# A change to a kernel

A Trainium2 kernel in raw Bass. Each change is traced through the code before it is run; then its result is given, and at the end why.

## The inputs

From the reference program:

~~~python
kernel_name = 'mk_prb_d1_jaxref_r8_2b400a'
_drawn_inputs = setup_inputs
def setup_inputs(seed: int=0):
    np.random.seed(seed)
    _w = jnp.asarray
    def _L0_attn_setup():
        import jax, jax.numpy as jnp
        import numpy as np
        B, S, D, H, F = (4, 1024, 128, 16, 64)
        DK = D // H
        EPS = 1e-06
        def _heads(x, W, b):
            y = jnp.einsum('bsd,de->bse', x, W) + b
            return y.reshape(x.shape[0], x.shape[1], H, DK).transpose(0, 2, 1, 3)
        key = jax.random.key(seed)
        ks = jax.random.split(key, 6)
        scale = 1.0 / np.sqrt(D)
        x = jax.random.normal(ks[0], (B, S, D), dtype=jnp.float32)
        Wq = jax.random.normal(ks[1], (D, D), dtype=jnp.float32) * scale
        Wk = jax.random.normal(ks[2], (D, D), dtype=jnp.float32) * scale
        Wv = jax.random.normal(ks[3], (D, D), dtype=jnp.float32) * scale
        Wo = jax.random.normal(ks[4], (D, D), dtype=jnp.float32) * scale
        rw = jax.random.normal(ks[5], (H, DK, F), dtype=jnp.float32) / np.sqrt(DK)
        zb = jnp.zeros((D,), dtype=jnp.float32)
        return {'x': x, 'Wq': Wq, 'bq': zb, 'Wk': Wk, 'bk': zb, 'Wv': Wv, 'bv': zb, 'Wo': Wo, 'bo': zb, 'rw': rw}
    _L0_attn_in = _L0_attn_setup()
    def _L0_ffn_setup():
        import jax, jax.numpy as jnp
        import numpy as np
        E, H, I = (8, 128, 512)
        B, S = (4, 256)
        key = jax.random.key(seed)
        k0, k1, k2, k3 = jax.random.split(key, 4)
        s = 0.02
        return {'hidden_states': jax.random.normal(k0, (B, S, H), dtype=jnp.float32), 'w1': jax.random.normal(k1, (E, H, I), dtype=jnp.float32) * s, 'b1': jnp.zeros((E, I), dtype=jnp.float32), 'w2': jax.random.normal(k2, (E, I, H), dtype=jnp.float32) * s, 'b2': jnp.zeros((E, H), dtype=jnp.float32), 'wr': jax.random.normal(k3, (H, E), dtype=jnp.float32) * s, 'br': jnp.zeros((E,), dtype=jnp.float32)}
    _L0_ffn_in = _L0_ffn_setup()
    _d = {'L0_attn_x': _L0_attn_in['x'], 'L0_attn_Wq': _L0_attn_in['Wq'], 'L0_attn_bq': _L0_attn_in['bq'], 'L0_attn_Wk': _L0_attn_in['Wk'], 'L0_attn_bk': _L0_attn_in['bk'], 'L0_attn_Wv': _L0_attn_in['Wv'], 'L0_attn_bv': _L0_attn_in['bv'], 'L0_attn_Wo': _L0_attn_in['Wo'], 'L0_attn_bo': _L0_attn_in['bo'], 'L0_attn_rw': _L0_attn_in['rw'], 'L0_ffn_w1': _L0_ffn_in['w1'], 'L0_ffn_b1': _L0_ffn_in['b1'], 'L0_ffn_w2': _L0_ffn_in['w2'], 'L0_ffn_b2': _L0_ffn_in['b2'], 'L0_ffn_wr': _L0_ffn_in['wr'], 'L0_ffn_br': _L0_ffn_in['br']}
    _x0 = _d['L0_attn_x']
    _d['L0_attn_x'] = jax.random.normal(jax.random.fold_in(jax.random.key(seed), 1), (16, 256, 128), dtype=_x0.dtype)
    del _x0
    return _d
def setup_inputs(seed=0):
    import zlib
    import numpy as np
    out = dict(_drawn_inputs(seed))
    spreads = {'L0_attn_bq': (0.0, 0.8),
     'L0_attn_bk': (0.0, 0.8),
     'L0_attn_bv': (0.0, 0.1),
     'L0_attn_bo': (0.0, 0.1),
     'L0_ffn_b1': (0.0, 0.636),
     'L0_ffn_b2': (0.0, 0.1),
     'L0_ffn_br': (0.0, 0.1)}
    factors = {}
    for name, (base, spread) in spreads.items():
        noise = np.random.default_rng([zlib.crc32(name.encode()), seed]).standard_normal(out[name].shape)
        drawn = base * np.exp(spread * noise) if base else spread * noise
        out[name] = jnp.asarray(drawn.astype(out[name].dtype))
    for name, factor in factors.items():
        out[name] = (out[name] * factor).astype(out[name].dtype)
    return out
~~~

## The kernel

This version passes the check below. Parts that the changes do not touch are left out, as marked.

~~~python
from contextlib import ExitStack
import concourse.bass as bass
from concourse import mybir
F32 = mybir.dt.float32
F32R = mybir.dt.float32r
BF16 = mybir.dt.bfloat16
I32 = mybir.dt.int32
ALU = mybir.AluOpType
ACT = mybir.ActivationFunctionType
AX = mybir.AxisListType
P = 128
D = 128
NBATCH, S = 16, 256
K = S // P
TILES = NBATCH * K
ROWS = NBATCH * S
H, DK, F = 16, 8, 64
G = 4
GH = H // G
GD = GH * DK
NC = H * F // P
HD = D // NC
E, I = 8, 512
IB = I // P
SLOTS = TILES + E - 1
XW = D + 2
CB = 2
CT = CB * K
CN = CB * S
# ... lines 30 to 45 stand in the diff
    ctx = ExitStack()
    with ctx:
        def sb(name, shape, dt):
            return ctx.enter_context(nc.sbuf_tensor(name, shape, dt))
        def sem(name):
# ... lines 51 to 62 stand in the diff
        wo_sb = sb("wo_sb", [P, D], F32)
        bq_col = sb("bq_col", [P, 1], F32)
# ... lines 65 to 71 left out
        ln_eps = sb("ln_eps", [P, 1], F32)
        comp = sb("comp", [P, CW], F32)
# ... lines 74 to 87 stand in the diff
        v_all = sb("v_all", [P, TILES, VW], F32)
        logits = v_all[:, :, D:VW]
        v_ones = [sb(f"v_ones{n}", [P, K, NC, 2 * HD], F32) for n in range(2)]
# ... lines 91 to 98 left out
        o_bias = [sb(f"o_bias{n}", [P, 2], F32) for n in range(2)]
        ka = [sb(f"ka{n}", [P, 2 * S], F32) for n in range(2)]
# ... lines 101 to 107 stand in the diff
        rank_i = sb("rank_i", [P, RT, E], I32)
        rank_w = sb("rank_w", [P, RT, E], F32)
# ... lines 110 to 119 left out
        place_a = sb("place_a", [P, E, TILES], F32)
# ... lines 121 to 126 stand in the diff
        expert_f = sb("expert_f", [P, SLOTS], F32)
        expert_no = sb("expert_no", [P, SLOTS], I32)
# ... lines 129 to 142 stand in the diff
        o_ps_t = ctx.enter_context(nc.psum_tensor("o_bank", [P, 512], F32))
        w_ps_t = ctx.enter_context(nc.psum_tensor("w_bank", [P, 512], F32))
# ... lines 145 to 147 left out
        v_bank = [t[:, 0:K * VW].rearrange("p (k n) -> p k n", k=K) for t in (o_ps_t, w_ps_t)]
        rank_bank = w_ps_t[:, 0:E * TILES].rearrange("p (e t) -> p e t", e=E)
# ... lines 150 to 158 stand in the diff
        eps_ready = sem("eps_ready")
        consts_ready = sem("consts_ready")
        rank_ready = sem("rank_ready")
        mask_ready = sem("mask_ready")
        bits_ready = sem("bits_ready")
# ... lines 164 to 172 stand in the diff
        qk_ps, qk_saved = sem("qk_ps"), sem("qk_saved")
# ... lines 174 to 195 stand in the diff
                eng.wait_ge(s, n)
        block = ctx.enter_context(nc.Block())
        @block.sync
        def _(sp):
# ... lines 200 to 206 left out
            sp.dma_start(wvr_sb[:, 0:D], Wv).then_inc(wts_in, 16)
            sp.dma_start(wvr_sb[:, D:VW], wr).then_inc(wts_in, 16)
            sp.dma_start(bq_col[:, :], bq.rearrange("(p a) -> p a", a=1)).then_inc(wts_in, 16)
            sp.dma_start(bk_col[:, :], bk.rearrange("(p a) -> p a", a=1)).then_inc(wts_in, 16)
            load_x(2)
            sp.wait_ge(vr_parts, 1)
# ... lines 213 to 256 stand in the diff
            def then(ins):
                steps[0] += 1
                ins.then_inc(pool_step, 1)
                pool.wait_ge(pool_step, steps[0])
# ... lines 261 to 265 left out
            def split_rows(c):
                then(pool.tensor_copy(comp_part[0][:, c], comp[:, c]))
                then(pool.tensor_tensor(comp[:, c], comp[:, c], comp_part[0][:, c], ALU.subtract))
                then(pool.tensor_copy(comp_part[1][:, c], comp[:, c]))
                then(pool.tensor_tensor(comp[:, c], comp[:, c], comp_part[1][:, c], ALU.subtract))
                return pool.tensor_copy(comp_part[2][:, c], comp[:, c])
            def normalise(c):
                pool.wait_ge(rstd_ready, c + 1)
                for t in range(c * CT, c * CT + NORM[c]):
                    ins = pool.tensor_scalar(rows_all[:, t, 0:D], x_all[:, t // K, (t % K) * D:(t % K + 1) * D],
# ... lines 276 to 289 stand in the diff
            pool.iota(row_i[:, :], [[0, 1]], base=0, channel_multiplier=1).then_inc(mask_ready, 1)
            then(pool.memset(before[:, :], 1.0))
            pool.affine_select(out=before[:, :], in_=before[:, :], compare_op=ALU.is_gt, fill=0.0, base=0,
                               pattern=[[1, P]], channel_multiplier=-1).then_inc(mask_ready, 1)
            then(pool.memset(keep[:, :, :], 1.0))
            pool.memset(keep[:, :, 0:1], 0.0).then_inc(mask_ready, 1)
            for n in range(2):
                pool.memset(k_feat[n][:, :, P:P + 1], EPS).then_inc(mask_ready, 1)
            for n in range(2):
# ... lines 299 to 315 stand in the diff
                pool.tensor_scalar(o_bias[b % 2][:, :], kv_sum[b % 2][:, :], EPS, den_eps[:, 0:1], ALU.mult, ALU.add) \
                    .then_inc(bias_ready, 1)
            def spread_v(b):
                pool.wait_ge(v_saved, b + 1)
# ... lines 320 to 328 stand in the diff
            for b in range(NBATCH):
# ... lines 330 to 363 stand in the diff
        @block.tensor
        def _(pe):
# ... lines 366 to 456 left out
            def out_project(b):
                pe.wait_ge(ka_ready, b + 3)
                due(pe, r_ready, b)
                for k in range(K):
                    pe.matmul(wo_bank[:, k * D:(k + 1) * D], ones_b[:, :], bias_o, start=True, stop=False)
                    ins = pe.matmul(wo_bank[:, k * D:(k + 1) * D], ka[(b + 3) % 2][:, S + k * P:S + (k + 1) * P], wo_sb[:, :],
                                    start=False, stop=True)
                ins.then_inc(wo_ps, 1)
            pe.wait_ge(rw_in, 16 * H)
            pe.wait_ge(qk_saved, 2 * CHUNKS)
            for i in range(NBATCH):
# ... lines 468 to 479 stand in the diff
                    pe.wait_ge(placed, 2)
# ... lines 481 to 485 left out
                    turn_outputs(i - 2)
# ... lines 487 to 524 stand in the diff
                    pe.wait_ge(y_ready, j - 1)
                pe.matmul(bank, ones_b[:, :], b2_rows[:, bass.ds(e * D, D)], start=True, stop=False)
                for a in range(IB):
                    ins = pe.matmul(bank, hidden_T[u][:, a * P:(a + 1) * P], w2_sb[:, bass.ds(e * IB * D + a * D, D)],
# ... lines 529 to 575 stand in the diff
        def _(act):
# ... lines 577 to 583 stand in the diff
            def deviation(c):
                act.wait_ge(mv_ready, c + 1)
                t = slice(c * CT, (c + 1) * CT)
                act.activation(std[:, t], meanvar[:, t, 1], ACT.Sqrt, bias=ln_eps[:, 0:1]).then_inc(std_ready, 1)
# ... lines 588 to 591 left out
            def save_qk(c, n):
                bank, bias, dst = ((q_bank, bq_col, q_all), (k_bank, bk_col, k_all))[n]
                act.wait_ge(qk_ps, 2 * c + n + 1)
                act.activation(dst[:, c * CN:(c + 1) * CN], bank[c % 2], ACT.Identity, bias=bias[:, 0:1]).then_inc(qk_saved, 1)
            def save_v(c, h):
                act.wait_ge(v_ps, 2 * c + h + 1)
                at = K * (CB * c + h)
                act.activation(v_all[:, at:at + K, :], v_bank[h], ACT.Copy) \
# ... lines 600 to 607 stand in the diff
            save_xnT(0)
# ... lines 609 to 629 left out
            def save_outputs(b):
# ... lines 631 to 634 left out
                for par in range(2):
                    act.activation(pk[s][:, par, :], o_bank[:, par * S:(par + 1) * S], ACT.Identity,
                                   bias=o_bias[s][:, par:par + 1]).then_inc(pk_ready, 1)
            def save_turned(i):
                lo = 0 if i <= NBATCH else S
                hi = 2 * S if i >= 3 else S
                act.wait_ge(turn_ps, i)
# ... lines 642 to 648 stand in the diff
                    act.wait_ge(gate_in, 1)
                    act.activation(gate_e[:, :], gate_d[:, :], ACT.Exp).then_inc(gate_exp, 1)
                if i >= 2:
                    save_outputs(i - 2)
# ... lines 653 to 686 stand in the diff
                for t in range(c * CT, (c + 1) * CT):
                    ins = dve.bn_stats(stats[:, t, :], x_all[:, t // K, (t % K) * D:(t % K + 1) * D])
                ins.then_inc(stats_ready, 1)
                dve.wait_ge(stats_ready, c + 1)
                for t in range(c * CT, (c + 1) * CT):
                    ins = dve.bn_aggr(meanvar[:, t, :], stats[:, t, :])
# ... lines 693 to 698 left out
            def then(ins):
                steps[0] += 1
                ins.then_inc(route, 1)
                dve.wait_ge(route, steps[0])
# ... lines 703 to 716 left out
            def normalise(c):
                dve.wait_ge(rstd_ready, c + 1)
                for t in range(c * CT + NORM[c], (c + 1) * CT):
                    ins = dve.tensor_scalar(rows_all[:, t, 0:D], x_all[:, t // K, (t % K) * D:(t % K + 1) * D],
                                            meanvar[:, t, 0:1], rstd[:, t:t + 1], ALU.subtract, ALU.mult)
                ins.then_inc(xn_dve, 1)
            for c in range(3):
# ... lines 724 to 730 stand in the diff
                    row_stats(c + 3)
# ... lines 732 to 739 left out
            dve.tensor_tensor(gate_d[:, :], top8[:, :, 1], top8[:, :, 0], ALU.subtract).then_inc(gate_in, 1)
            dve.wait_ge(mask_ready, 1)
            then(dve.tensor_scalar(bit_i[:, 0:1], row_i[:, :], 3, 1, ALU.arith_shift_right, ALU.bitwise_and))
            then(dve.tensor_scalar(bit_i[:, 1:2], row_i[:, :], 4, 1, ALU.arith_shift_right, ALU.bitwise_and))
            then(dve.tensor_copy(bit_f[:, :], bit_i[:, :]))
            then(dve.tensor_copy(head_mask[:, F:P], strided(bit_f[:, 0:1], [(0, F)])))
# ... lines 746 to 752 stand in the diff
                then(dve.tensor_tensor_scan(tiles_upto[:, :], ones_f[:, 0:E], tiles_f[:, :], 0.0, ALU.mult, ALU.add))
                then(dve.tensor_tensor(first_slot[:, :], tiles_upto[:, :], tiles_f[:, :], ALU.subtract))
                then(dve.tensor_scalar(first_slot[:, :], first_slot[:, :], float(P), None, ALU.mult))
            def place_rows():
                then(dve.tensor_tensor(place_a[:, :, :], rank_bank, strided(first_slot[:, 0:1], [(1, E), (0, TILES)]),
# ... lines 758 to 764 stand in the diff
            def name_experts():
                then(dve.tensor_tensor(passed[:, :, :], strided(slot_no[:, 0:1], [(1, SLOTS), (0, E)]),
                                       strided(tiles_upto[:, 0:1], [(0, SLOTS), (1, E)]), ALU.is_ge))
                then(dve.tensor_reduce(expert_f[:, :], passed[:, :, :], AX.X, ALU.add))
                dve.tensor_scalar(expert_no[:, :], expert_f[:, :], float(E - 1), None, ALU.min).then_inc(placed, 1)
# ... lines 770 to 775 left out
            def q_relu(b):
                s = b % 2
                dve.wait_ge(qf_ps, b + 1)
                due(dve, o_ps, b - 1)
                dve.tensor_scalar(q_feat[s][:, NC // 2:NC, :].rearrange("p c n -> p (c n)"), feat[1][:, :],
# ... lines 781 to 788 stand in the diff
                dve.reciprocal(inv_den[:, :].rearrange("p (c h) -> p c h", h=2),
                               strided(o_bank[:, HD:HD + 1], [(2 * HD, K * NC), (DK, 2)])).then_inc(inv_ready, 1)
# ... lines 791 to 795 left out
            def mask_kv(b):
# ... lines 797 to 800 left out
                for par in range(2):
                    dve.scalar_tensor_tensor(out=kv_T[s][:, par, :], in0=kv_bank[:, par, 0:P],
# ... lines 803 to 809 stand in the diff
                    residual(i - 4)
# ... lines 811 to 816 left out
                if i == 1:
# ... lines 818 to 873 stand in the diff
def kernel(L0_attn_x, L0_attn_Wq, L0_attn_bq, L0_attn_Wk, L0_attn_bk, L0_attn_Wv, L0_attn_bv, L0_attn_Wo, L0_attn_bo,
# ... lines 875 to 890 left out
~~~

## The check

Each version is built for the chip and then run in the instruction-level simulator with its race detector on. The run must end, and the outputs must be finite and agree with the reference within bounds. A version can fail by a data race, a semaphore race, a deadlock, NaN or inf, wrong values, a read of memory that it has not written, or a refusal by the build. The simulator fills memory that was never written with NaN and refuses most reads of bytes that still belong to an earlier tile.

## Change 1, to the kernel above

~~~diff
--- before.py
+++ after.py
@@ -30,16 +30,24 @@
 CHUNKS = NBATCH // CB
 VW = D + E
 RT = 8
+MERGED = 11
+LATE = NBATCH - MERGED
+AHEAD = 8
 SLOT_RING = 10
-RES_RING = 6
 Y_RING = 8
-RING = 3
+W1_RING = 4
+X_RING = 4
+H_RING = 4
+HID = 3
+REGS = 3
 EARLY = 4
+EARLY_X = {1: range(K * MERGED, K * MERGED + 3), 2: range(K * MERGED + 3, K * MERGED + 6), 3: range(K * MERGED + 6, TILES)}
 NORM = [2] + [3] * (CHUNKS - 1)
-COMP = I * E // P
 COMP2 = D * E // P
 BP = (2 * D + E) // E
-CW = COMP + COMP2 + E
+CW = COMP2 + E
+RW = 2 * XW
+WX = I + IB
 LN_EPS = 1e-5
 EPS = 1e-6
 def build(nc, x, Wq, bq, Wk, bk, Wv, bv, Wo, bo, rw, w1, b1, w2, b2, wr, br, out):
@@ -51,12 +59,13 @@
             return ctx.enter_context(nc.semaphore(name))
         def strided(ap, dims):
             return bass.AP(ap.tensor, ap.offset, [list(ap.ap[0])] + [list(d) for d in dims])
-        sorted_x = nc.dram_tensor("sorted_x", [SLOTS * P, XW], F32, kind="Internal").ap()
-        resid = nc.dram_tensor("resid", [ROWS, D], F32, kind="Internal").ap()
+        sorted_r = nc.dram_tensor("sorted_r", [SLOTS * P, RW], F32, kind="Internal").ap()
+        w1x = nc.dram_tensor("w1x", [E * P, WX], F32, kind="Internal").ap()
+        halves = sorted_r.rearrange("q (h w) -> (q h) w", h=2)
         ident = sb("ident", [P, P], F32)
         before = sb("before", [P, P], BF16)
         ones_b = sb("ones_b", [P, P], BF16)
-        ones_f = sb("ones_f", [P, XW], F32)
+        ones_f = sb("ones_f", [P, RW], F32)
         wq_sb = sb("wq_sb", [P, D], F32)
         wk_sb = sb("wk_sb", [P, D], F32)
         wvr_sb = sb("wvr_sb", [P, VW], F32)
@@ -74,14 +83,12 @@
         comp_part = [sb(f"comp_part{n}", [P, CW], BF16) for n in range(3)]
         bias_vro = sb("bias_vro", [P, VW + D], BF16)
         bias_vr, bias_o = bias_vro[:, 0:VW], bias_vro[:, VW:VW + D]
-        b1_rows = sb("b1_rows", [P, E * I], BF16)
         b2_rows = sb("b2_rows", [P, E * D], BF16)
-        w1_hi = sb("w1_hi", [P, E * I], F32R)
-        w1_lo = sb("w1_lo", [P, E * I], F32R)
-        stage = [sb(f"stage{n}", [P, 2 * I], F32) for n in range(2)]
+        b1_in = sb("b1_in", [E * IB, P], F32)
+        b1_T = sb("b1_T", [P, E * IB], F32)
+        w2_sb = sb("w2_sb", [P, E * IB * D], F32)
         x_all = sb("x_all", [P, NBATCH, K * D], F32)
-        rows_all = sb("rows_all", [P, TILES, XW], F32)
-        w2_sb = rows_all[:, :, :].rearrange("p t w -> p (t w)")[:, 0:E * IB * D]
+        rows_all = sb("rows_all", [P, TILES, RW], F32)
         xnT = [sb(f"xnT{n}", [P, CN], F32) for n in range(2)]
         q_all = sb("q_all", [P, NBATCH * S], F32)
         k_all = sb("k_all", [P, NBATCH * S], F32)
@@ -101,7 +108,6 @@
         pk = [sb(f"pk{n}", [P, 2, S], F32) for n in range(2)]
         inv_den = sb("inv_den", [P, K * H], F32)
         attn_tok = [sb(f"attn_tok{n}", [P, K, D], F32) for n in range(2)]
-        res = [sb(f"res{n}", [P, K * D], F32) for n in range(2)]
         warm = sb("warm", [P, 1], F32)
         top8 = sb("top8", [P, TILES, E], F32)
         is_top = sb("is_top", [P, RT, E], F32)
@@ -121,6 +127,8 @@
         place_b = sb("place_b", [P, E, TILES], F32)
         place_f = sb("place_f", [P, TILES], F32)
         place_i = sb("place_i", [P, TILES], I32)
+        place_x = sb("place_x", [P, TILES], I32)
+        place_r = sb("place_r", [P, TILES], I32)
         slot_no_i = sb("slot_no_i", [P, SLOTS], I32)
         slot_no = sb("slot_no", [P, SLOTS], F32)
         passed = sb("passed", [P, SLOTS, E], F32)
@@ -129,14 +137,11 @@
         gate_d = sb("gate_d", [P, TILES], F32)
         gate_e = sb("gate_e", [P, TILES], F32)
         gate_s = sb("gate_s", [P, TILES], F32)
-        slot_rows = [xnT[u // 3][:, (u % 3) * XW:(u % 3 + 1) * XW] if u < 6 else sb(f"slot_rows{u}", [P, XW], F32)
-                     for u in range(SLOT_RING)]
-        res_slot = [k_all[:, u * D:(u + 1) * D] for u in range(RES_RING)]
-        xsT_hi = [sb(f"xsT_hi{u}", [P, P], F32R) for u in range(RING)]
-        xsT_lo = [sb(f"xsT_lo{u}", [P, P], F32R) for u in range(RING)]
-        hidden = [q_all[:, u * I:(u + 1) * I] for u in range(RING)]
-        hidden_T = [q_all[:, (RING + u) * I:(RING + u + 1) * I] for u in range(RING)]
-        y_sb = [k_all[:, (RES_RING + u) * D:(RES_RING + u + 1) * D] for u in range(Y_RING)]
+        slot_rows = [sb(f"slot_rows{u}", [P, RW], F32) for u in range(SLOT_RING)]
+        w1_slot = [sb(f"w1_slot{u}", [P, WX], F32) for u in range(W1_RING)]
+        xsT = [sb(f"xsT{u}", [P, P], F32) for u in range(X_RING)]
+        hidden_T = [q_all[:, u * I:(u + 1) * I] for u in range(H_RING)]
+        y_sb = [k_all[:, u * D:(u + 1) * D] for u in range(Y_RING)]
         feat = [ctx.enter_context(nc.psum_tensor(f"feat{n}", [P, 1024], F32)) for n in range(2)]
         kv_ps_t = ctx.enter_context(nc.psum_tensor("kv_bank", [P, 512], F32))
         kt_ps_t = ctx.enter_context(nc.psum_tensor("kt_bank", [P, 512], F32))
@@ -150,9 +155,9 @@
         count_bank = w_ps_t[:, E * TILES:E * TILES + E]
         kv_bank = kv_ps_t[:, 0:2 * (P + 1)].rearrange("p (a n) -> p a n", a=2)
         o_bank, kt_bank, wo_bank = o_ps_t[:, :], kt_ps_t[:, :], w_ps_t[:, 0:K * D]
-        hid_bank = [feat[0][:, 0:I], feat[0][:, I:2 * I]]
-        hidT_bank = [feat[1][:, 0:I], feat[1][:, I:2 * I]]
-        xsT_bank = kv_ps_t[:, 0:P]
+        b1_bank = w_ps_t[:, 512 - E * IB:512]
+        hid_bank = [feat[0][:, 0:I], feat[0][:, I:2 * I], feat[1][:, 0:I]]
+        xsT_bank = [kv_ps_t[:, 0:P], feat[1][:, I:I + P]]
         y_bank = [o_ps_t[:, 0:D], kt_ps_t[:, 0:D]]
         zeroed = sem("zeroed")
         ones_made = sem("ones_made")
@@ -164,9 +169,9 @@
         pool_step = sem("pool_step")
         x_in = [sem(f"x_in{c}") for c in range(CHUNKS)]
         wts_in, wo_in, vr_in, b_in, rw_in = sem("wts_in"), sem("wo_in"), sem("vr_in"), sem("b_in"), sem("rw_in")
-        vr_parts, b_parts, vro_in, b12_in = sem("vr_parts"), sem("b_parts"), sem("vro_in"), sem("b12_in")
-        stage_in = [sem(f"stage_in{n}") for n in range(4)]
-        w1_ready, w2_in, filled = sem("w1_ready"), sem("w2_in"), sem("filled")
+        vr_parts, b_parts, vro_in, b2_in = sem("vr_parts"), sem("b_parts"), sem("vro_in"), sem("b2_in")
+        b1_loaded, b1_ready, w1x_in = sem("b1_loaded"), sem("b1_ready"), sem("w1x_in")
+        w2_in, filled = sem("w2_in"), sem("filled")
         stats_ready, mv_ready, std_ready, rstd_ready = sem("stats_ready"), sem("mv_ready"), sem("std_ready"), sem("rstd_ready")
         xn_ready, xn_dve = sem("xn_ready"), sem("xn_dve")
         xnT_ps, xnT_ready = sem("xnT_ps"), sem("xnT_ready")
@@ -174,22 +179,22 @@
         v_ps, v_saved = sem("v_ps"), sem("v_saved")
         v_spread = sem("v_spread")
         route, spread = sem("route"), sem("spread")
-        counted, gate_in, gate_exp, placed, scattered = sem("counted"), sem("gate_in"), sem("gate_exp"), sem("placed"), sem("scattered")
+        counted, gate_in, gate_exp, placed = sem("counted"), sem("gate_in"), sem("gate_exp"), sem("placed")
+        x_moved, r_moved = sem("x_moved"), sem("r_moved")
         kf_ps, qf_ps, kv_ps, turn_ps = sem("kf_ps"), sem("qf_ps"), sem("kv_ps"), sem("turn_ps")
         o_ps, pkT_ps, wo_ps = sem("o_ps"), sem("pkT_ps"), sem("wo_ps")
         k_act, k_dve, q_act, q_dve = sem("k_act"), sem("k_dve"), sem("q_act"), sem("q_dve")
         kv_ready, bias_ready, ka_ready, pk_ready = sem("kv_ready"), sem("bias_ready"), sem("ka_ready"), sem("pk_ready")
         inv_ready, tok_ready = sem("inv_ready"), sem("tok_ready")
-        r_ready, r_stored = sem("r_ready"), [sem(f"r_stored{n}") for n in range(2)]
+        r_ready = sem("r_ready")
         slot_in = [sem(f"slot_in{u}") for u in range(SLOT_RING)]
-        res_in = [sem(f"res_in{u}") for u in range(RES_RING)]
-        xsT_ps, xs_hi, xs_lo = sem("xsT_ps"), sem("xs_hi"), sem("xs_lo")
+        r_in = [sem(f"r_in{u}") for u in range(AHEAD)]
+        w1_in = [sem(f"w1_in{u}") for u in range(W1_RING)]
+        xsT_ps, xsT_ready = sem("xsT_ps"), sem("xsT_ready")
         hid_ps, hid_ready = sem("hid_ps"), sem("hid_ready")
-        hidT_ps, hidT_ready = sem("hidT_ps"), sem("hidT_ready")
         y_ps, y_gated, y_ready = sem("y_ps"), sem("y_gated"), sem("y_ready")
         y_out = [sem(f"y_out{u}") for u in range(Y_RING)]
         x_b = x.rearrange("b (p k) d -> b p (k d)", k=K)
-        res_b = resid.rearrange("(b p k) d -> b p (k d)", p=P, k=K)
         out_rows = out.rearrange("b s d -> (b s) d")
         def due(eng, s, n):
             if n > 0:
@@ -213,44 +218,59 @@
             sp.wait_ge(zeroed, 3)
             for n in range(3):
                 sp.dma_start(bias_vro[n:n + 1, :].rearrange("a (p e) -> a p e", e=E),
-                             comp_part[n][0:BP, COMP + COMP2:CW]).then_inc(vro_in, 16)
+                             comp_part[n][0:BP, COMP2:CW]).then_inc(vro_in, 16)
             for c in range(3, CHUNKS):
                 load_x(c)
             for h in range(H):
                 sp.dma_start(rw_bd[h * DK:(h + 1) * DK, (h % GH) * F:(h % GH + 1) * F], rw[h]).then_inc(rw_in, 16)
-            sp.wait_ge(zeroed, 5)
+            sp.wait_ge(ones_made, 1)
+            sp.dma_start(sorted_r.rearrange("(j p) w -> p j w", p=P),
+                         strided(ones_f[:, :], [(0, SLOTS), (1, RW)])).then_inc(filled, 16)
+            sp.dma_start(w1x[:, 0:I], w1.rearrange("e p n -> (e p) n")).then_inc(w1x_in, 16)
+            sp.dma_start(w2_sb[:, :].rearrange("p (e a d) -> p e a d", e=E, a=IB),
+                         w2.rearrange("e (a p) d -> p e a d", p=P)).then_inc(w2_in, 16)
+            sp.wait_ge(zeroed, 4)
             sp.wait_ge(b_parts, 1)
             for n in range(3):
-                sp.dma_start(b1_rows[n:n + 1, :].rearrange("a (p e) -> a p e", e=COMP),
-                             comp_part[n][:, 0:COMP]).then_inc(b12_in, 16)
                 sp.dma_start(b2_rows[n:n + 1, :].rearrange("a (p e) -> a p e", e=COMP2),
-                             comp_part[n][:, COMP:COMP + COMP2]).then_inc(b12_in, 16)
-            sp.wait_ge(ones_made, 1)
-            sp.dma_start(sorted_x.rearrange("(j p) w -> p j w", p=P),
-                         strided(ones_f[:, :], [(0, SLOTS), (1, XW)])).then_inc(filled, 16)
-            for n in range(2):
-                sp.dma_start(stage[n][:, :].rearrange("p (e n) -> p e n", e=2),
-                             w1[2 * n:2 * n + 2].rearrange("e p n -> p e n")).then_inc(stage_in[n], 16)
-            def store_res(b):
-                sp.wait_ge(r_ready, b + 1)
-                sp.dma_start(res_b[b], res[b % 2][:, :]).then_inc(r_stored[b % 2], 16)
+                             comp_part[n][:, 0:COMP2]).then_inc(b2_in, 16)
+            sp.wait_ge(b1_ready, 1)
+            sp.dma_start(w1x[:, I:WX].rearrange("(e p) a -> p e a", p=P),
+                         b1_T[:, :].rearrange("p (e a) -> p e a", a=IB)).then_inc(w1x_in, 16)
+            w1_reg = [sp.alloc_register(f"w1_of{n}") for n in range(2)]
+            def load_w1(j):
+                sp.reg_load(w1_reg[j % 2], expert_no[0:1, j:j + 1])
+                e = sp.snap(w1_reg[j % 2], min_val=0, max_val=E - 1)
+                due(sp, hid_ps, j - W1_RING + 1)
+                due(sp, hid_ready, IB * (j - W1_RING + 1))
+                sp.dma_start(w1_slot[j % W1_RING][:, :], w1x[bass.ds(e * P, P), :]).then_inc(w1_in[j % W1_RING], 16)
+            def load_x_part(j):
+                sp.dma_start(slot_rows[j][:, 0:XW], sorted_r[j * P:(j + 1) * P, 0:XW]).then_inc(slot_in[j], 16)
+            def load_r_part(j):
+                sp.dma_start(slot_rows[j][:, XW:RW], sorted_r[j * P:(j + 1) * P, XW:RW]).then_inc(r_in[j], 16)
             def load_slot(j):
                 u = j % SLOT_RING
                 due(sp, y_out[(j - SLOT_RING) % Y_RING], 16 * ((j - SLOT_RING) // Y_RING + 1))
-                sp.dma_start(slot_rows[u][:, :], sorted_x[j * P:(j + 1) * P, :]).then_inc(slot_in[u], 16)
-            for b in range(NBATCH - 8):
-                store_res(b)
-            sp.wait_ge(scattered, 16 * TILES)
-            for j in range(2):
-                load_slot(j)
-            sp.dma_start(w2_sb.rearrange("p (e a d) -> p e a d", e=E, a=IB),
-                         w2.rearrange("e (a p) d -> p e a d", p=P)).then_inc(w2_in, 16)
-            for j in range(2, SLOT_RING):
-                load_slot(j)
-            for b in range(NBATCH - 8, NBATCH):
-                store_res(b)
-            for j in range(SLOT_RING, SLOTS):
-                load_slot(j)
+                sp.dma_start(slot_rows[u][:, :], sorted_r[j * P:(j + 1) * P, :]).then_inc(slot_in[u], 16)
+            sp.wait_ge(w1x_in, 32)
+            sp.wait_ge(placed, 3)
+            for j in range(W1_RING):
+                load_w1(j)
+            sp.wait_ge(x_moved, 16 * TILES)
+            for j in range(AHEAD):
+                load_x_part(j)
+            sp.wait_ge(r_moved, 16 * LATE * K)
+            for j in range(AHEAD):
+                load_r_part(j)
+                if j < 4:
+                    load_w1(j + W1_RING)
+            for j in range(AHEAD, SLOTS):
+                load_w1(j)
+                if j == AHEAD:
+                    load_slot(j)
+                    load_slot(j + 1)
+                if j + 2 < SLOTS:
+                    load_slot(j + 2)
         @block.gpsimd
         def _(pool):
             steps = [0]
@@ -276,14 +296,14 @@
                                              meanvar[:, t, 0:1], rstd[:, t:t + 1], ALU.subtract, ALU.mult)
                 ins.then_inc(xn_ready, 1)
             pool.wait_ge(vr_in, 16 * 3)
-            split_rows(slice(COMP + COMP2, CW)).then_inc(vr_parts, 1)
+            split_rows(slice(COMP2, CW)).then_inc(vr_parts, 1)
             normalise(0)
             then(pool.iota(rank_i[:, :, :], [[0, RT], [-1, E]], base=E, channel_multiplier=0))
             pool.tensor_copy(rank_w[:, :, :], rank_i[:, :, :]).then_inc(rank_ready, 1)
             for c in range(1, 4):
                 normalise(c)
-            pool.wait_ge(b_in, 16 * 2)
-            split_rows(slice(0, COMP + COMP2)).then_inc(b_parts, 1)
+            pool.wait_ge(b_in, 16)
+            split_rows(slice(0, COMP2)).then_inc(b_parts, 1)
             pool.memset(ones_f[:, :], 1.0).then_inc(ones_made, 1)
             for c in range(4, CHUNKS):
                 normalise(c)
@@ -299,17 +319,9 @@
                 pool.memset(v_ones[n][:, :, :, HD:2 * HD], 1.0).then_inc(mask_ready, 1)
             then(pool.iota(slot_no_i[:, :], [[1, SLOTS]], base=0, channel_multiplier=0))
             pool.tensor_copy(slot_no[:, :], slot_no_i[:, :]).then_inc(mask_ready, 1)
+            pool.memset(rows_all[:, :, XW + D:RW], 0.0).then_inc(mask_ready, 1)
             pool.iota(rows_all[:, :, D + 1:XW].bitcast(I32), [[K * P, NBATCH], [1, K]], base=0, channel_multiplier=K) \
                 .then_inc(mask_ready, 1)
-            def split_w1(n):
-                c = slice(n * 2 * I, (n + 1) * 2 * I)
-                pool.wait_ge(stage_in[n], 16)
-                then(pool.tensor_copy(w1_hi[:, c], stage[n % 2][:, :]))
-                pool.tensor_tensor(w1_lo[:, c], stage[n % 2][:, :], w1_hi[:, c], ALU.subtract).then_inc(w1_ready, 1)
-                if n < 2:
-                    pool.wait_ge(w1_ready, n + 1)
-                    pool.dma_start(stage[n][:, :].rearrange("p (e n) -> p e n", e=2),
-                                   w1[2 * n + 4:2 * n + 6].rearrange("e p n -> p e n")).then_inc(stage_in[n + 2], 16)
             def out_bias(b):
                 pool.wait_ge(kv_ready, 2 * (b + 1))
                 due(pool, pk_ready, 2 * (b - 1))
@@ -320,9 +332,15 @@
                 due(pool, kv_ps, b - 1)
                 pool.tensor_copy(v_ones[b % 2][:, :, :, 0:HD],
                                  v_all[:, K * b:K * (b + 1), 0:D].rearrange("p k (c d) -> p k c d", d=HD)).then_inc(v_spread, 1)
-            def scatter(t):
-                pool.indirect_dma_start(sorted_x, bass.IndirectOffsetOnAxis(ap=place_i[:, t:t + 1], axis=0),
-                                        rows_all[:, t, :], None).then_inc(scattered, 16)
+            def move_x(t):
+                pool.indirect_dma_start(halves, bass.IndirectOffsetOnAxis(ap=place_x[:, t:t + 1], axis=0),
+                                        rows_all[:, t, 0:XW], None).then_inc(x_moved, 16)
+            def move_r(t):
+                pool.indirect_dma_start(halves, bass.IndirectOffsetOnAxis(ap=place_r[:, t:t + 1], axis=0),
+                                        rows_all[:, t, XW:RW], None).then_inc(r_moved, 16)
+            def move_both(t):
+                pool.indirect_dma_start(sorted_r, bass.IndirectOffsetOnAxis(ap=place_i[:, t:t + 1], axis=0),
+                                        rows_all[:, t, :], None).then_inc(x_moved, 16)
             pool.wait_ge(bits_ready, 1)
             for b in range(2):
                 spread_v(b)
@@ -330,34 +348,30 @@
                 out_bias(b)
                 if b + 2 < NBATCH:
                     spread_v(b + 2)
-                if b == 2:
+                if b == 1:
                     pool.wait_ge(placed, 2)
                     pool.wait_ge(filled, 16)
-                    pool.wait_ge(mask_ready, 9)
-                if 2 <= b < 10:
-                    for t in range(4 * (b - 2), 4 * (b - 1)):
-                        scatter(t)
-                if 10 <= b < 14:
-                    split_w1(b - 10)
-            def fetch_res(j):
-                pool.wait_ge(slot_in[j % SLOT_RING], 16 * (j // SLOT_RING + 1))
-                due(pool, y_ready, j - RES_RING + 1)
-                pool.indirect_dma_start(res_slot[j % RES_RING], None, resid,
-                                        bass.IndirectOffsetOnAxis(ap=slot_rows[j % SLOT_RING][:, D + 1:XW].bitcast(I32), axis=0),
-                                        bounds_check=ROWS - 1, oob_is_err=False).then_inc(res_in[j % RES_RING], 16)
+                    pool.wait_ge(mask_ready, 10)
+                if 1 <= b < 4:
+                    for n, t in enumerate(EARLY_X[b]):
+                        if n < 2:
+                            pool.wait_ge((kf_ps, qf_ps)[n], b + 2)
+                        move_x(t)
+                if 4 <= b < 4 + MERGED:
+                    pool.wait_ge(r_ready, b - 3)
+                    for k in range(K):
+                        pool.wait_ge((kf_ps, qf_ps)[k], b + 2)
+                        move_both(K * (b - 4) + k)
+            for b in range(MERGED, NBATCH):
+                pool.wait_ge(r_ready, b + 1)
+                for k in range(K):
+                    move_r(K * b + k)
             def put(j):
                 pool.wait_ge(y_ready, j + 1)
                 pool.indirect_dma_start(out_rows, bass.IndirectOffsetOnAxis(ap=slot_rows[j % SLOT_RING][:, D + 1:XW].bitcast(I32), axis=0),
                                         y_sb[j % Y_RING], None, bounds_check=ROWS - 1, oob_is_err=False) \
                     .then_inc(y_out[j % Y_RING], 16)
-            for n in range(2):
-                pool.wait_ge(r_stored[n], 16 * NBATCH // 2)
-            AHEAD = 4
-            for j in range(AHEAD):
-                fetch_res(j)
             for j in range(SLOTS):
-                if j + AHEAD < SLOTS:
-                    fetch_res(j + AHEAD)
                 put(j)
             for u in range(Y_RING):
                 pool.wait_ge(y_out[u], 16 * ((SLOTS - 1 - u) // Y_RING + 1))
@@ -468,12 +482,14 @@
                 k_features(i)
                 if i == 0:
                     pe.wait_ge(spread, 2)
-                    pe.wait_ge(mask_ready, 9)
+                    pe.wait_ge(mask_ready, 10)
                     pe.wait_ge(v_saved, 2 * CHUNKS)
                     pe.matmul(rank_bank, before[:, :], onehot[:, :, :], start=True, stop=False)
                     pe.matmul(rank_bank, ones_b[:, :], earlier[:, :, :], start=False, stop=True)
                     pe.matmul(count_bank, ones_b[:, :], strided(upto[:, 0, TILES - 1:TILES], [(TILES, E)]),
                               start=True, stop=True).then_inc(counted, 1)
+                    pe.wait_ge(b1_loaded, 16)
+                    pe.transpose(b1_bank, b1_in[:, :], ident[0:E * IB, 0:E * IB]).then_inc(counted, 1)
                 if i >= 2:
                     outputs(i - 2)
                 if i == 4:
@@ -487,38 +503,28 @@
                 if i >= 1:
                     turn(i)
                 key_values(i)
-            expert_reg = [pe.alloc_register(f"expert{n}") for n in range(RING)]
+            expert_reg = [pe.alloc_register(f"expert{n}") for n in range(REGS)]
             def read_expert(j):
-                pe.reg_load(expert_reg[j % RING], expert_no[0:1, j:j + 1])
+                pe.reg_load(expert_reg[j % REGS], expert_no[0:1, j:j + 1])
             def expert_in(j):
-                return pe.snap(expert_reg[j % RING], min_val=0, max_val=E - 1)
+                return pe.snap(expert_reg[j % REGS], min_val=0, max_val=E - 1)
             def turn_slot(j):
                 pe.wait_ge(slot_in[j % SLOT_RING], 16 * (j // SLOT_RING + 1))
-                due(pe, xs_hi, j)
-                due(pe, xs_lo, j)
-                pe.transpose(xsT_bank, slot_rows[j % SLOT_RING][:, 0:D], ident[:, :]).then_inc(xsT_ps, 1)
+                due(pe, xsT_ready, j - 1)
+                pe.transpose(xsT_bank[j % 2], slot_rows[j % SLOT_RING][:, 0:D], ident[:, :]).then_inc(xsT_ps, 1)
             def up(j):
-                u, bank = j % RING, hid_bank[j % 2]
+                bank = hid_bank[j % HID]
+                pe.wait_ge(w1_in[j % W1_RING], 16 * (j // W1_RING + 1))
+                pe.wait_ge(xsT_ready, j + 1)
+                due(pe, hid_ready, IB * (j - HID + 1))
+                for a in range(IB):
+                    ins = pe.matmul(bank[:, a * P:(a + 1) * P], w1_slot[j % W1_RING][:, a * P:(a + 1) * P], xsT[j % X_RING][:, :],
+                                    start=True, stop=True)
+                ins.then_inc(hid_ps, 1)
+            def down(j):
+                u, bank = j % H_RING, y_bank[j % 2]
                 e = expert_in(j)
-                pe.wait_ge(xs_hi, j + 1)
-                pe.wait_ge(xs_lo, j + 1)
-                due(pe, hid_ready, j - 1)
-                w = bass.ds(e * I, I)
-                pe.matmul(bank, ones_b[:, :], b1_rows[:, w], start=True, stop=False)
-                pe.matmul(bank, xsT_hi[u][:, :], w1_hi[:, w], start=False, stop=False)
-                pe.matmul(bank, xsT_hi[u][:, :], w1_lo[:, w], start=False, stop=False)
-                pe.matmul(bank, xsT_lo[u][:, :], w1_hi[:, w], start=False, stop=True).then_inc(hid_ps, 1)
-            def turn_hidden(j):
-                u = j % RING
-                pe.wait_ge(hid_ready, j + 1)
-                due(pe, hidT_ready, j - 1)
-                for a in range(IB):
-                    ins = pe.transpose(hidT_bank[j % 2][:, a * P:(a + 1) * P], hidden[u][:, a * P:(a + 1) * P], ident[:, :])
-                ins.then_inc(hidT_ps, 1)
-            def down(j):
-                u, bank = j % RING, y_bank[j % 2]
-                e = expert_in(j)
-                pe.wait_ge(hidT_ready, j + 1)
+                pe.wait_ge(hid_ready, IB * (j + 1))
                 if j - 2 < EARLY:
                     due(pe, y_gated, j - 1)
                 else:
@@ -529,47 +535,41 @@
                                     start=False, stop=(a == IB - 1))
                 ins.then_inc(y_ps, 1)
             pe.wait_ge(placed, 3)
-            pe.wait_ge(w1_ready, 4)
-            pe.wait_ge(b12_in, 16 * 6)
+            pe.wait_ge(b2_in, 16 * 3)
+            pe.wait_ge(w2_in, 16)
             outputs(14)
             pe.wait_ge(kv_ready, 2 * NBATCH)
-            read_expert(0)
             turn_slot(0)
             out_project(12)
             pe.wait_ge(q_act, NBATCH)
             pe.wait_ge(q_dve, NBATCH)
+            turn_slot(1)
             up(0)
             turn_outputs(14)
             turn(16)
             outputs(15)
-            read_expert(1)
-            turn_slot(1)
+            up(1)
             out_project(13)
-            up(1)
-            turn_hidden(0)
+            turn_slot(2)
             turn_outputs(15)
             turn(17)
             out_project(14)
-            read_expert(2)
-            turn_slot(2)
             up(2)
-            turn_hidden(1)
+            turn_slot(3)
+            read_expert(0)
             turn(18)
-            pe.wait_ge(w2_in, 16)
             down(0)
+            read_expert(1)
+            turn_slot(4)
             out_project(15)
-            read_expert(3)
-            turn_slot(3)
             pe.wait_ge(ka_ready, 18)
             for j in range(3, SLOTS):
                 up(j)
-                if j + 1 < SLOTS:
-                    turn_slot(j + 1)
-                turn_hidden(j - 1)
+                read_expert(j - 1)
+                if j + 2 < SLOTS:
+                    turn_slot(j + 2)
                 down(j - 2)
-                if j + 1 < SLOTS:
-                    read_expert(j + 1)
-            turn_hidden(SLOTS - 1)
+            read_expert(SLOTS - 1)
             down(SLOTS - 2)
             down(SLOTS - 1)
         @block.scalar
@@ -577,7 +577,7 @@
             act.wait_ge(eps_ready, 1)
             act.activation(warm[:, :], ln_eps[:, :], ACT.Sqrt)
             act.wait_ge(zeroed, 2)
-            vr = comp[:, COMP + COMP2:CW]
+            vr = comp[:, COMP2:CW]
             act.dma_start(vr[0:D // E, :], bv.rearrange("(a n) -> a n", n=E)).then_inc(vr_in, 16)
             act.dma_start(vr[D // E:D // E + 1, :], br.rearrange("(a n) -> a n", n=E)).then_inc(vr_in, 16)
             act.dma_start(vr[D // E + 1:BP, :], bo.rearrange("(a n) -> a n", n=E)).then_inc(vr_in, 16)
@@ -600,8 +600,8 @@
                     .then_inc(v_saved, 1)
             deviation(0)
             deviation(1)
-            act.dma_start(comp[:, 0:COMP], b1.rearrange("e (a n) -> (e a) n", n=COMP)).then_inc(b_in, 16)
-            act.dma_start(comp[:, COMP:COMP + COMP2], b2.rearrange("e (a n) -> (e a) n", n=COMP2)).then_inc(b_in, 16)
+            act.dma_start(b1_in[:, :], b1.rearrange("e (a n) -> (e a) n", n=P)).then_inc(b1_loaded, 16)
+            act.dma_start(comp[:, 0:COMP2], b2.rearrange("e (a n) -> (e a) n", n=COMP2)).then_inc(b_in, 16)
             act.dma_start(wo_sb[:, :], Wo).then_inc(wo_in, 16)
             deviation(2)
             act.wait_ge(wts_in, 16 * 6)
@@ -642,7 +642,7 @@
                 due(act, o_ps, i - 2)
                 due(act, wo_ps, i - 4)
                 act.activation(ka[i % 2][:, lo:hi], kt_bank[:, lo:hi], ACT.Copy).then_inc(ka_ready, 1)
-            act.wait_ge(mask_ready, 9)
+            act.wait_ge(mask_ready, 10)
             for i in range(NBATCH):
                 k_relu(i)
                 if i == 0:
@@ -653,34 +653,26 @@
                 q_relu(i)
                 if i >= 1:
                     save_turned(i)
-            def slot_hi(j):
-                act.wait_ge(xsT_ps, j + 1)
-                due(act, hid_ps, j - RING + 1)
-                act.activation(xsT_hi[j % RING][:, :], xsT_bank, ACT.Copy).then_inc(xs_hi, 1)
             def gelu(j):
                 act.wait_ge(hid_ps, j + 1)
-                due(act, hidT_ps, j - RING + 1)
-                act.activation(hidden[j % RING], hid_bank[j % 2], ACT.Gelu).then_inc(hid_ready, 1)
+                due(act, y_ps, j - H_RING + 1)
+                for a in range(IB):
+                    act.activation(hidden_T[j % H_RING][:, a * P:(a + 1) * P], hid_bank[j % HID][:, a * P:(a + 1) * P], ACT.Gelu,
+                                   bias=w1_slot[j % W1_RING][:, I + a:I + a + 1]).then_inc(hid_ready, 1)
             save_outputs(14)
-            slot_hi(0)
             gelu(0)
             save_turned(16)
             save_outputs(15)
-            slot_hi(1)
             gelu(1)
             save_turned(17)
-            slot_hi(2)
             gelu(2)
             save_turned(18)
-            slot_hi(3)
             for j in range(3, SLOTS):
                 gelu(j)
-                if j + 1 < SLOTS:
-                    slot_hi(j + 1)
         @block.vector
         def _(dve):
             dve.memset(rw_bd[:, :], 0.0).then_inc(zeroed, 1)
-            dve.memset(comp[:, COMP + COMP2:CW], 0.0).then_inc(zeroed, 1)
+            dve.memset(comp[:, COMP2:CW], 0.0).then_inc(zeroed, 1)
             dve.memset(bias_vro[:, :].bitcast(F32), 0.0).then_inc(zeroed, 1)
             def row_stats(c):
                 dve.wait_ge(x_in[c], 16)
@@ -724,7 +716,6 @@
                 row_stats(c)
                 row_scale(c)
                 normalise(c)
-            dve.memset(b1_rows[:, :].bitcast(F32), 0.0).then_inc(zeroed, 1)
             dve.memset(b2_rows[:, :].bitcast(F32), 0.0).then_inc(zeroed, 1)
             for c in range(CHUNKS):
                 if c + 3 < CHUNKS:
@@ -746,7 +737,8 @@
             then(dve.tensor_scalar(head_mask[:, 0:F], head_mask[:, F:P], -1.0, 1.0, ALU.mult, ALU.add))
             dve.tensor_scalar(den_eps[:, :], bit_f[:, 1:2], EPS, None, ALU.mult).then_inc(bits_ready, 1)
             def count_slots():
-                dve.wait_ge(counted, 1)
+                dve.wait_ge(counted, 2)
+                dve.tensor_copy(b1_T[:, :], b1_bank).then_inc(b1_ready, 1)
                 then(dve.tensor_scalar(cnt_i[:, :], count_bank, float(P - 1), None, ALU.add))
                 then(dve.tensor_scalar(tiles_i[:, :], cnt_i[:, :], 7, None, ALU.arith_shift_right))
                 then(dve.tensor_copy(tiles_f[:, :], tiles_i[:, :]))
@@ -758,7 +750,9 @@
                                        ALU.add))
                 then(dve.tensor_tensor(place_b[:, :, :], place_a[:, :, :], onehot[:, :, :], ALU.mult))
                 then(dve.tensor_reduce(place_f[:, :], place_b[:, :, :].rearrange("p e t -> p t e"), AX.X, ALU.add))
-                dve.tensor_copy(place_i[:, :], place_f[:, :]).then_inc(placed, 1)
+                then(dve.tensor_copy(place_i[:, :], place_f[:, :]))
+                then(dve.tensor_tensor(place_x[:, :], place_i[:, :], place_i[:, :], ALU.add))
+                dve.tensor_scalar(place_r[:, :], place_x[:, :], 1, None, ALU.add).then_inc(placed, 1)
                 dve.wait_ge(gate_exp, 1)
                 then(dve.tensor_scalar(gate_s[:, :], gate_e[:, :], 1.0, None, ALU.add))
                 dve.reciprocal(rows_all[:, :, D], gate_s[:, :]).then_inc(placed, 1)
@@ -781,8 +775,8 @@
                                   0.0, None, ALU.max).then_inc(q_dve, 1)
             def residual(b):
                 dve.wait_ge(wo_ps, b + 1)
-                due(dve, r_stored[b % 2], 16 * (b // 2))
-                dve.tensor_tensor(res[b % 2][:, :], wo_bank, x_all[:, b, :], ALU.add).then_inc(r_ready, 1)
+                dve.tensor_tensor(rows_all[:, K * b:K * (b + 1), XW:XW + D], wo_bank.rearrange("p (k d) -> p k d", k=K),
+                                  x_all[:, b, :].rearrange("p (k d) -> p k d", k=K), ALU.add).then_inc(r_ready, 1)
             def token_rows(b):
                 s = b % 2
                 dve.wait_ge(pkT_ps, b + 1)
@@ -803,7 +797,7 @@
                                              scalar=kv_bank[:, par, P:P + 1], in1=head_mask[:, :],
                                              op0=ALU.add, op1=ALU.mult,
                                              accum_out=kv_sum[s][:, par:par + 1]).then_inc(kv_ready, 1)
-            dve.wait_ge(mask_ready, 9)
+            dve.wait_ge(mask_ready, 10)
             for i in range(NBATCH):
                 k_relu(i)
                 if i >= 4:
@@ -818,56 +812,49 @@
                     place_rows()
                 if i == 2:
                     name_experts()
-            def slot_lo(j):
-                u = j % RING
-                dve.wait_ge(xs_hi, j + 1)
-                due(dve, hid_ps, j - RING + 1)
-                dve.tensor_tensor(xsT_lo[u][:, :], xsT_bank, xsT_hi[u][:, :].bitcast(F32), ALU.subtract).then_inc(xs_lo, 1)
-            def save_hidT(j):
-                dve.wait_ge(hidT_ps, j + 1)
-                due(dve, y_ps, j - RING + 1)
-                dve.tensor_copy(hidden_T[j % RING], hidT_bank[j % 2]).then_inc(hidT_ready, 1)
+            def save_xsT(j):
+                dve.wait_ge(xsT_ps, j + 1)
+                due(dve, hid_ps, j - X_RING + 1)
+                dve.tensor_copy(xsT[j % X_RING][:, :], xsT_bank[j % 2]).then_inc(xsT_ready, 1)
             def gate_y(j):
                 dve.wait_ge(y_ps, j + 1)
                 dve.tensor_scalar(y_sb[j % Y_RING], y_bank[j % 2], slot_rows[j % SLOT_RING][:, D:D + 1], None,
                                   ALU.mult).then_inc(y_gated, 1)
             def add_res(j):
                 dve.wait_ge(y_gated, j + 1)
-                dve.wait_ge(res_in[j % RES_RING], 16 * (j // RES_RING + 1))
-                dve.tensor_tensor(y_sb[j % Y_RING], y_sb[j % Y_RING], res_slot[j % RES_RING], ALU.add) \
+                dve.wait_ge(r_in[j], 16)
+                dve.tensor_tensor(y_sb[j % Y_RING], y_sb[j % Y_RING], slot_rows[j % SLOT_RING][:, XW:XW + D], ALU.add) \
                     .then_inc(y_ready, 1)
             def finish_y(j):
                 dve.wait_ge(y_ps, j + 1)
-                dve.wait_ge(res_in[j % RES_RING], 16 * (j // RES_RING + 1))
+                if j < AHEAD:
+                    dve.wait_ge(r_in[j], 16)
                 due(dve, y_out[j % Y_RING], 16 * (j // Y_RING))
                 dve.scalar_tensor_tensor(out=y_sb[j % Y_RING], in0=y_bank[j % 2],
-                                         scalar=slot_rows[j % SLOT_RING][:, D:D + 1], in1=res_slot[j % RES_RING],
+                                         scalar=slot_rows[j % SLOT_RING][:, D:D + 1], in1=slot_rows[j % SLOT_RING][:, XW:XW + D],
                                          op0=ALU.mult, op1=ALU.add).then_inc(y_ready, 1)
+            save_xsT(0)
             residual(12)
-            slot_lo(0)
+            save_xsT(1)
             token_rows(14)
             residual(13)
-            slot_lo(1)
-            save_hidT(0)
+            save_xsT(2)
             token_rows(15)
             residual(14)
-            slot_lo(2)
-            save_hidT(1)
+            save_xsT(3)
             gate_y(0)
+            save_xsT(4)
             residual(15)
-            slot_lo(3)
             for j in range(3, SLOTS):
-                save_hidT(j - 1)
+                if j + 2 < SLOTS:
+                    save_xsT(j + 2)
                 if j - 2 < EARLY:
                     gate_y(j - 2)
                 else:
                     finish_y(j - 2)
-                if j + 1 < SLOTS:
-                    slot_lo(j + 1)
                 if j == EARLY + 1:
                     for n in range(EARLY):
                         add_res(n)
-            save_hidT(SLOTS - 1)
             finish_y(SLOTS - 2)
             finish_y(SLOTS - 1)
 _NAMES = ["x", "Wq", "bq", "Wk", "bk", "Wv", "bv", "Wo", "bo", "rw", "w1", "b1", "w2", "b2", "wr", "br"]
~~~

### Trace

1. The diff in order.
   - Constants: `MERGED=11`, `LATE=5`, `AHEAD=8`, rings, `RW=260`, `WX=516`; `COMP` goes.
   - DRAM: `sorted_r`, its view `halves`, and `w1x` replace `sorted_x` and `resid`.
   - SBUF: `b1_rows`, `w1_hi/lo`, `stage`, `res` go. `b1_in`, `b1_T`, own `w2_sb`, wider `rows_all`, `place_x/r`, `slot_rows`, `w1_slot`, `xsT` come.
   - PSUM: `b1_bank`, three `hid_bank`, two `xsT_bank`.
   - Semaphores: `x_moved`, `r_moved`, `r_in`, `w1_in`, `xsT_ready` and others.
   - SP: fill, weight and slot loads rewritten. Pool: three kinds of scatter. PE: b1 transpose, transposed up-projection. ACT: gelu with bias. DVE: `b1_T`, `place_x/r`, `residual` into `rows_all`, the tail.

2. Space. Per partition about 8 KiB (`b1_rows`), 32 KiB (`w1_hi/lo`), 8 KiB (`stage`) and 2 KiB (`res`) go. About 16 KiB (`w2_sb`), 16.25 KiB (`rows_all`), 8.1 KiB each for `w1_slot` and extra `slot_rows` come. The total does not grow. Semaphores: 18 old ones removed (4+1+1+2+6+2+2), 18 new (3+2+8+4+1), and `b12_in` is renamed.

3. Counts. `zeroed` now has rw_bd, comp, bias_vro, b2_rows: 4, and SP waits 4. `mask_ready`: row_i, before, keep, two k_feat, two v_ones, slot_no, the new memset, iota: 10, and all four full waits say 10. `b_in` has one DMA, wait 16. `b2_in` has three, wait 48. `placed` still gets one from `place_r`, one from the reciprocal, one from `name_experts`.

4. Bias b1. `b1_in` is [32,128], row e*4+a; the transpose with `ident[0:32,0:32]` gives [128,32] in columns 480:512 of w_bank. rank_bank holds 0:256 and count_bank 256:264, so columns do not meet. Could DVE read that bank while PE transposes? `dve.wait_ge(counted, 2)` covers both increments. The transpose clears bits only, and later out_project waits `placed` 2, which follows the copy. `w1x[e*128+p, I+a]` receives b1[e, a*128+p], which matches the gelu bias column `I+a`.

5. `rows_all` bytes before a read: 0:D by normalise, D by the reciprocal, D+1 by iota, XW:XW+D by `residual`, the last two by memset. Is any moved unwritten? `move_x` uses 0:XW after `placed` 2 and `mask_ready` 10. `move_both` for batch b-4 waits `r_ready` b-3. `move_r` for b waits `r_ready` b+1. Closed. The fill is 1.0, so an empty slot's row number is 1065353216 and `bounds_check` drops it.

6. Scatter counts. EARLY_X has tiles 22-24, 25-27, 28-31: ten. `move_both` runs b=4..14, tiles 0..21. Together 32, matching `16 * TILES`. `move_r` does tiles 22..31: 160, matching `16 * LATE * K`. `halves` has row length 130 and offset 0: index 2*place is the x half, plus 1 the residual half. Largest index under 9984 is exact in fp32. `place_i` and `place_x` go through `then`, so the chain is ordered.

7. Do SP reads race the scatters? `load_x_part` waits all x_moved, while some `move_r` may still be in flight. These write columns 130:260 and the load reads 0:130 of each row: disjoint bytes. `load_r_part` and `load_slot` follow both waits. The fill is awaited by `pool.wait_ge(filled, 16)` before the first scatter.

8. Pool pacing waits. At b=14 the wait is kf_ps or qf_ps >= 16, the last feature count. Pool has by then issued `out_bias(14)` and `spread_v(15)`? `spread_v(b+2)` at b=13 is index 15, so key_values up to 15 is supplied. At b=1, `spread_v(3)` precedes `placed` 2, and DVE reaches it at i=1. `r_ready` b-3 comes from DVE at i=b. The exact placement of q_features in PE's loop is left out; nothing printed there needs Pool beyond what is issued.

9. Tail, first trips. PE: turn_slot(0), out_project(12), turn_slot(1), up(0). DVE: save_xsT(0), residual(12), save_xsT(1), token_rows(14), residual(13), save_xsT(2), token_rows(15). ACT: gelu(0), save_turned(16), save_outputs(15), gelu(1), save_turned(17). up(1) needs xsT_ready 2; out_project(13) needs ka_ready 16 and r_ready 13; out_project(14) needs ka_ready 17; up(2) needs save_xsT(2), behind residual(13), whose product is already issued. turn_slot(4) needs xsT_ready 3. Then out_project(15), residual(15), r_ready 16, move_r for batch 15, load_r_part. No cycle.

10. Does the slot loop stall? up(4) needs load_w1(4): hid_ps 1, hid_ready 4. turn_slot(8) at PE j=6 needs load_slot(8), after load_w1(8): hid_ps 5, hid_ready 20, both from up(4) and gelu(4), which needs y_ps 1. load_slot(10) needs put(0), from add_res(0) at DVE j=5, after down(3) at PE j=5. Middle trip m=20: turn_slot(22) needs put(12), from finish_y(12) at DVE j=14. Last: j=38 has no turn; read_expert(38), down(37), down(38) close.

11. Reuse. w1_slot: hid_ps and hid_ready of j-4 (PE and ACT readers). hid_bank: hid_ready 4*(j-2), gelu(j-3). xsT: hid_ps j-3. xsT_bank: save j-2. hidden_T: y_ps j-3. y_sb: y_out. slot_rows: y_out of j-10, which follows its transpose, gate, residual and index reads. The first use of feat by up(0) and turn_slot(1) follows q_act and q_dve 16; kv bank follows kv_ready 32. y_bank[0] at down(0) comes after turn(18); the printed lines do not show its token wait, but that neighbour was there before. y_bank[1] follows ka_ready 18.

12. PSUM collisions. The Trainium skill's PSUM page says two engines on one bank and quadrant collide even at different columns. hid_bank[2] is feat[1]'s first bank and xsT_bank[1] its second, each 2 KiB, so ACT reads of hid_bank[2] and PE writes of xsT_bank[1] never share one. Four start=True matmuls in one hid bank clear bits only; none accumulates later, so data stay.

13. Values and operands. lhsT is w1 [d, hidden], rhs xsT [d, rows]: output is hidden transposed, which down takes as lhsT. `residual` and `finish_y` each have one PSUM tensor input. finish_y(j>=8) has no r_in, but load_slot brings the full row and slot_in reaches DVE through PE's y_ps. y_ready order is add_res 0..3, then 4, and down(6) waits 5. PE registers: iteration j loads j-1 and uses j-2, distinct modulo 3.

14. Weighing. No fault was found. The riskiest new access is the half-row load beside in-flight `move_r`, closed by `load_x_part` reading only `0:XW` after `x_moved` 512. The remaining doubt is how finely the race detector sees indirect writes, and the builder's handling of dynamic SP loads. The forecast is a pass.

Verdict before the run: it passes the check (chance of passing: 77 in 100).

### Result

The version passed the check. It also gave the right result on a Trainium2 chip.

## Why change 1 passed

A near version failed with a semaphore race:

~~~text
SemaphoreRace: Pool (I-676) waits for semaphore $119 b_in >= 16, which can be met by Activation (I-4451) (incremented it to 16) and also by Activation (I-4452) (incremented it to 32): on hardware the wait may pass after either.
~~~

From that version to this one:

~~~diff
--- before.py
+++ after.py
@@ -66,5 +66,5 @@
         before = sb("before", [P, P], BF16)
         ones_b = sb("ones_b", [P, P], BF16)
-        ones_f = sb("ones_f", [P, XW], F32)
+        ones_f = sb("ones_f", [P, RW], F32)
         wq_sb = sb("wq_sb", [P, D], F32)
         wk_sb = sb("wk_sb", [P, D], F32)
@@ -171,5 +171,5 @@
         wts_in, wo_in, vr_in, b_in, rw_in = sem("wts_in"), sem("wo_in"), sem("vr_in"), sem("b_in"), sem("rw_in")
         vr_parts, b_parts, vro_in, b2_in = sem("vr_parts"), sem("b_parts"), sem("vro_in"), sem("b2_in")
-        b1_ready, w1x_in = sem("b1_ready"), sem("w1x_in")
+        b1_loaded, b1_ready, w1x_in = sem("b1_loaded"), sem("b1_ready"), sem("w1x_in")
         w2_in, filled = sem("w2_in"), sem("filled")
         stats_ready, mv_ready, std_ready, rstd_ready = sem("stats_ready"), sem("mv_ready"), sem("std_ready"), sem("rstd_ready")
@@ -225,6 +225,6 @@
                 sp.dma_start(rw_bd[h * DK:(h + 1) * DK, (h % GH) * F:(h % GH + 1) * F], rw[h]).then_inc(rw_in, 16)
             sp.wait_ge(ones_made, 1)
-            sp.dma_start(sorted_r[:, 0:XW].rearrange("(j p) w -> p j w", p=P),
-                         strided(ones_f[:, :], [(0, SLOTS), (1, XW)])).then_inc(filled, 16)
+            sp.dma_start(sorted_r.rearrange("(j p) w -> p j w", p=P),
+                         strided(ones_f[:, :], [(0, SLOTS), (1, RW)])).then_inc(filled, 16)
             sp.dma_start(w1x[:, 0:I], w1.rearrange("e p n -> (e p) n")).then_inc(w1x_in, 16)
             sp.dma_start(w2_sb[:, :].rearrange("p (e a d) -> p e a d", e=E, a=IB),
@@ -489,5 +489,5 @@
                     pe.matmul(count_bank, ones_b[:, :], strided(upto[:, 0, TILES - 1:TILES], [(TILES, E)]),
                               start=True, stop=True).then_inc(counted, 1)
-                    pe.wait_ge(b_in, 32)
+                    pe.wait_ge(b1_loaded, 16)
                     pe.transpose(b1_bank, b1_in[:, :], ident[0:E * IB, 0:E * IB]).then_inc(counted, 1)
                 if i >= 2:
@@ -601,5 +601,5 @@
             deviation(0)
             deviation(1)
-            act.dma_start(b1_in[:, :], b1.rearrange("e (a n) -> (e a) n", n=P)).then_inc(b_in, 16)
+            act.dma_start(b1_in[:, :], b1.rearrange("e (a n) -> (e a) n", n=P)).then_inc(b1_loaded, 16)
             act.dma_start(comp[:, 0:COMP2], b2.rearrange("e (a n) -> (e a) n", n=COMP2)).then_inc(b_in, 16)
             act.dma_start(wo_sb[:, :], Wo).then_inc(wo_in, 16)
~~~

The place most easily broken is `b_in`. Before the change two ACT DMAs, for `b1` and `b2`, fed it, and Pool waited for both with `pool.wait_ge(b_in, 16 * 2)`. Now Pool splits only the `b2` part and waits `pool.wait_ge(b_in, 16)`, while PE alone needs `b1_in`.

The near version kept both DMAs on `b_in`. The message names that wait in Pool and two Activation instructions, incrementing to 16 and to 32; the only increments of `b_in` in the printed code are the two ACT `dma_start` calls for `b1_in` and `comp`. Pool could then run `split_rows(slice(0, COMP2))` after only `b1` had landed. PE's `pe.wait_ge(b_in, 32)` was sound, since 32 needs both.

This version moves `b1` to `b1_loaded`, and PE waits `pe.wait_ge(b1_loaded, 16)`, so one DMA alone can meet each wait. The message states the deciding rule. The Trainium skill's DMA page supports it: completion is not FIFO per issuing engine, and with two DMAs in flight on one semaphore a wait can pass on the other's counts. `w1x_in` also takes two DMAs, but is awaited only at its total, 32.

The diff also widens the fill from `0:XW` to whole rows; the message does not concern it, but without it the `XW:RW` half of an empty slot would be read unwritten.

Another new risk is the slot load beside unfinished `move_r`. It closes because `load_x_part` reads columns `0:XW` after `x_moved` 512, and `move_r` writes `XW:RW`.

The trace in hindsight. The forecast was right. Step 3 decided it: "`b_in` has one DMA, wait 16", which is the very count that the near version broke. It gave that as a bare count, without saying that `b1` had been moved to `b1_loaded`, and step 4 did not check that semaphore's single DMA. Recounted: 18 semaphores out and 18 in, `mask_ready` 10, `x_moved` 512, `r_moved` 160, and 9984 half rows. The token wait before `down(0)` in step 11 rests on left-out lines, and step 8 leans on the unprinted place of the query features. The run settles step 14's doubts about indirect writes and SP's dynamic loads for the simulator; the chip run gave the right result.

To carry over. When a wait on a semaphore shared by several DMAs is lowered because its engine now needs only one of them, check that the other DMA has moved to its own semaphore, or that its increment is ordered after the wait or after the increments that the wait counts; otherwise a wait below the total does not tell which DMA has landed.
